# A change to a kernel

A Trainium2 kernel in raw Bass. Each change is traced through the code before it is run; then its result is given, and at the end why.

## The inputs

From the reference program:

~~~python
kernel_name = 'mk_gnn_preln_d4_gnn_r16_1cbc2b'
~~~

The reference program's inputs, by name, type and shape:

~~~text
x: float32 [3125, 160]
src: int32 [103125]
dst: int32 [103125]
edge_attr_12: float32 [103125, 12]
edge_attr_16: float32 [103125, 16]
edge_attr_32: float32 [103125, 32]
edge_attr_4: float32 [103125, 4]
node_vec1: float32 [3125, 1]
L0_gnn_W_sc0: float32 [64, 64]
L0_gnn_W_sc1: float32 [32, 32]
L0_gnn_W_l1_0: float32 [64, 64]
L0_gnn_W_l1_1: float32 [32, 32]
L0_gnn_W_fc1: float32 [12, 100]
L0_gnn_W_fc2: float32 [100, 192]
L0_gnn_W_l2_0: float32 [96, 64]
L0_gnn_W_l2_1: float32 [96, 32]
L1_gnn_W1: float32 [64, 8, 64]
L1_gnn_W2: float32 [32, 8, 64]
L1_gnn_W3: float32 [64, 8, 32]
L1_gnn_W4: float32 [32, 8, 32]
L1_gnn_Wm: float32 [160, 160]
L1_gnn_bm: float32 [160]
L1_gnn_Wu: float32 [320, 160]
L1_gnn_bu: float32 [160]
L2_gnn_Wm_ss: float32 [64, 64]
L2_gnn_Wm_vv: float32 [32, 64]
L2_gnn_Wm_sv: float32 [64, 32]
L2_gnn_Wm_vs: float32 [32, 32]
L2_gnn_Lm_s: float32 [64, 64]
L2_gnn_Lm_v: float32 [32, 32]
L2_gnn_Wu_ss: float32 [64, 64, 64]
L2_gnn_Wu_vv: float32 [32, 32, 64]
L2_gnn_Wu_sv: float32 [64, 32, 32]
L2_gnn_Wu_vs: float32 [32, 64, 32]
L2_gnn_Lu_s: float32 [64, 64]
L2_gnn_Lu_v: float32 [32, 32]
L3_gnn_gamma_s: float32 [64]
L3_gnn_beta_s: float32 [64]
L3_gnn_gamma_v: float32 [32]
L3_gnn_Ws_src: float32 [64, 64]
L3_gnn_Wv_src: float32 [32, 32]
L3_gnn_Ws_dst: float32 [64, 64]
L3_gnn_Wv_dst: float32 [32, 32]
L3_gnn_W_rbf: float32 [16, 224]
L3_gnn_W_alpha: float32 [96, 64]
L3_gnn_alpha_dot: float32 [1, 4, 16]
L3_gnn_Ws_val: float32 [96, 64]
L3_gnn_Wv_val: float32 [128, 32]
L3_gnn_Wg: float32 [64, 32]
L3_gnn_w2_ss: float32 [64]
L3_gnn_w2_sv: float32 [64]
L3_gnn_w2_vs: float32 [32]
L3_gnn_w2_vv0: float32 [32]
L3_gnn_w2_vv1: float32 [32]
L3_gnn_Ws_vlin: float32 [96, 64]
L3_gnn_Wv_vlin: float32 [128, 32]
L3_gnn_Wps: float32 [64, 64]
L3_gnn_Wpv: float32 [32, 32]
~~~

## The kernel

This version passes the check below. Parts that the changes do not touch are left out, as marked.

~~~python
import itertools
from contextlib import ExitStack
import numpy as np
import concourse.bass as bass
from concourse import mybir
ALU = mybir.AluOpType
ACT = mybir.ActivationFunctionType
AX = mybir.AxisListType
F32 = mybir.dt.float32
F16 = mybir.dt.float16
I32 = mybir.dt.int32
U32 = mybir.dt.uint32
P = 128
N = 3125
E = 103125
D = 160
CS, CV = 64, 32
NB = -(-N // P)
NP = NB * P
LN_EPS = 1e-5
TPC = 28
# ... lines 22 to 27 left out
G = 8
BINS_D = NB
FINE = P // G
BINS_S = NB * FINE
ALL_D = BINS_D + 1
ALL_S = BINS_S + 1
BINS = ALL_S + ALL_D
ALL_C = NB + 1
QUAD = 4
PAIR = 2
# ... lines 38 to 48 stand in the diff
PW = PAIR * WORDS_D
S_DST, S_NODE, S_LOC, S_E4, S_E32 = 0, 1, 2, 3, 7
WORDS_S = 39
# ... lines 52 to 64 left out
class Steps:
    def __init__(self, eng, sem, per=0, base=0):
        self.eng, self.sem, self.per, self.base, self.turn, self.k = eng, sem, per, base, None, 0
    def begin(self, turn):
        self.turn, self.k = turn, 0
    def done(self, ins):
        ins.then_inc(self.sem, 1)
        self.k += 1
        return self.k
    def value(self, k):
        return self.base + k if self.turn is None else self.turn * self.per + (self.base + k)
    def after(self, k=None):
        self.eng.wait_ge(self.sem, self.value(self.k if k is None else k))
    def link(self, ins):
        self.done(ins)
        self.after()
    def end(self):
        assert self.turn is None or self.k == self.per, (self.k, self.per)
def free(ap, *dims):
    return bass.AP(ap.tensor, ap.offset, [list(ap.ap[0])] + [list(d) for d in dims])
def by_part(v, axis_i):
    return v[..., CS + axis_i:D:3]
def stage_setup(nc, A, K):
    with ExitStack() as ctx:
        sb = lambda n, s, d=F32: ctx.enter_context(nc.sbuf_tensor(n, s, d))
        sem = ctx.enter_context(Semaphores(nc))
        raw = sb("x_raw", [P, NB, D])
        x_in, x_padded, dve_steps, iota_done = sem("x_in"), sem("x_padded"), sem("dve_steps"), sem("iota_done")
        last = N - (NB - 1) * P
# ... lines 94 to 116 left out
                v.done(nc.vector.tensor_copy(K["slot_f"][:, :], K["slot_i"][:, :]))
# ... lines 118 to 127 left out
                v.done(nc.vector.tensor_copy(K["X"][:, :, 0:CS], raw[:, :, 0:CS]))
                for i in range(3):
                    v.done(nc.vector.tensor_copy(K["X"][:, :, CS + CV * i:CS + CV * (i + 1)], by_part(raw, i)))
                v.after()
def stage_sort(nc, A, K, first_layer):
    with ExitStack() as ctx:
        sb = lambda n, s, d=F32: ctx.enter_context(nc.sbuf_tensor(n, s, d))
        sem = ctx.enter_context(Semaphores(nc))
# ... lines 136 to 143 left out
        hots = sb("onehots", [P, TPC, BINS], F16)
        chunk_keys = sb("chunk_keys", [P, 2, TPC])
# ... lines 146 to 152 stand in the diff
        ea32 = sb("ea32", [P, 2, TPC, 32])
        row_d = sb("row_d", [P, 2, TPC, WORDS_D])
        row_s = sb("row_s", [P, 2, TPC, WORDS_S])
# ... lines 156 to 158 left out
        HI = -(-ALL_S // LO)
        assert HI * LO == ALL_C * FINE
        ROW = LO + ALL_D
        setup = ctx.enter_context(ExitStack())
        setup_sb = lambda n, s, d=F32: setup.enter_context(nc.sbuf_tensor(n, s, d))
        total = setup_sb("total", [P, BINS])
# ... lines 165 to 171 stand in the diff
        zero_h = setup_sb("zero_h", [P, ROW], F16)
        PAD_R = 54
        spread_i = setup_sb("spread_rows_i", [P, PAD_R], I32)
        pad_d, pad_s = setup_sb("pad_rows_d", [P, PAD_R, WORDS_D]), setup_sb("pad_rows_s", [P, PAD_R, WORDS_S])
# ... lines 176 to 178 left out
        table, row_of = setup_sb("hist_table", [HI + 1, ROW]), setup_sb("hist_row_of", [HI + 1, HI + 1, P])
        rank = ctx.enter_context(nc.psum_tensor("rank", [P, 2, SETS, 512], F32))
        counts, hist = rank[0:HI + 1, 0, 0, :], rank[:, 0, 1, :]
        RS, RD = slice(0, ALL_S), slice(ALL_S, BINS)
# ... lines 183 to 185 left out
        bins_out, cleared, zeros_written, spread = sem("bins_out"), sem("cleared"), sem("zeros_written"), sem("spread")
        with nc.Block() as block:
            @block.sync
            def _(sp):
                sp.wait_ge(keys_padded, 2)
                for name, tile in (("src", src), ("dst", dst)):
                    a = A[name]
                    sp.dma_start(tile[:, 0:NCH - 1, :], a[0:(NCH - 1) * CHUNK].rearrange("(c p t) -> p c t", p=P, t=TPC)).then_inc(keys_in, 16)
                    at = (NCH - 1) * CHUNK
                    sp.dma_start(tile[0:TAIL_P, NCH - 1, :], a[at:at + TAIL_P * TPC].rearrange("(p t) -> p t", t=TPC)).then_inc(keys_in, 16)
# ... lines 196 to 204 stand in the diff
                nc.vector.memset(src[:, NCH - 1, :], BINS_S * G).then_inc(keys_padded, 1)
                nc.vector.memset(dst[:, NCH - 1, :], BINS_D * P).then_inc(keys_padded, 1)
# ... lines 207 to 218 left out
                sG, sP = G.bit_length() - 1, P.bit_length() - 1
# ... lines 220 to 243 left out
                nc.vector.memset(junk[:, 2, 0:1], 0.0).then_inc(keys_ready, 1)
# ... lines 245 to 259 left out
                nc.vector.tensor_copy(table[:, :], counts[:, 0:ROW]).then_inc(hist_copied, 1)
                dve.wait_ge(hist_done, 1)
                sQ = (PAIR * P).bit_length() - 1
# ... lines 263 to 276 stand in the diff
                v.link(nc.vector.tensor_copy(rows_c, coarse_i[:, :]))
                v.link(nc.vector.tensor_scalar(rows_c, rows_c, float(PAIR), None, ALU.mult))
# ... lines 279 to 291 stand in the diff
                v.done(nc.vector.tensor_scalar(start_i[:, 1, :], start_i[:, 0, :], P - 1, None, ALU.bitwise_and))
# ... lines 293 to 298 stand in the diff
                v.done(nc.vector.tensor_copy(ends_h[CV:2 * CV, 0, RS], start_i[CV:2 * CV, 1, :]))
                v.link(nc.vector.tensor_scalar(last_i[:, 1, :], last_i[:, 0, :], P - 1, None, ALU.bitwise_and))
# ... lines 301 to 317 stand in the diff
            def _(pool):
                nc.gpsimd.iota(spread_i[:, :], pattern=[[N // PAD_R, PAD_R]], base=0, channel_multiplier=0).then_inc(spread, 1)
            @block.tensor
            def _(pe):
# ... lines 322 to 336 left out
                nc.tensor.matmul(hist[:, HI * LO:HI * LO + ALL_D], row_of[:, HI, :], table[:, LO:ROW], start=True, stop=True).then_inc(hist_done, 1)
            @block.scalar
            def _(act):
# ... lines 340 to 342 left out
                for buf, pad, words in ((K["rows_d"], pad_d, WORDS_D), (K["rows_s"], pad_s, WORDS_S)):
                    flat = buf.rearrange("(p r) w -> p (r w)", p=P)
                    total, most = flat.shape[1], PAD_R * words
# ... lines 346 to 351 left out
        with ExitStack() as ctx2:
# ... lines 353 to 355 left out
            rows_built, keyed, hot, ranked, placed, pos_ready, pool_seen, pe_seen, sent = (
# ... lines 357 to 365 left out
            with nc.Block() as block:
# ... lines 367 to 384 left out
                def _(act):
                    act.sem_inc(rows_built, 2)
                    def rows(c, k, loaded):
                        act.wait_ge(sent, c + 1)
                        act.wait_ge(attr_in[k], loaded)
                        cols = bass.ds(c * TPC, TPC)
# ... lines 391 to 485 left out
                            for o, rows_, tile in ((0, K["rows_s"], row_s), (1, K["rows_d"], row_d)):
# ... lines 487 to 497 left out
def consts(nc, ctx, A):
    sb = lambda n, s, d=F32: ctx.enter_context(nc.sbuf_tensor(n, s, d))
    K = {
        "X": sb("x_nodes", [P, NB, D]), "z": sb("node_attr", [P, NB]), "ident": sb("ident", [P, P]),
# ... lines 502 to 505 left out
        "rows_d": nc.dram_tensor("rows_by_dst", [ROWS_D, WORDS_D], F32).ap(),
        "rows_s": nc.dram_tensor("rows_by_src", [ROWS_S, WORDS_S], F32).ap(),
        "table0": nc.dram_tensor("node_table0", [NP, D], F32).ap(),
        "table1": nc.dram_tensor("node_table1", [NP, D + 1], F32).ap(),
        "table2": nc.dram_tensor("node_table2", [NP, D + CV], F32).ap(),
# ... lines 511 to 517 stand in the diff
    return K
def stage_norm(nc, K, H, tag, clear, load):
    with ExitStack() as ctx:
        sb = lambda n, s, d=F32: ctx.enter_context(nc.sbuf_tensor(tag + "_" + n, s, d))
        sem = ctx.enter_context(Semaphores(nc))
# ... lines 523 to 526 left out
        with nc.Block() as block:
            @block.vector
            def _(dve):
# ... lines 530 to 532 left out
                v.link(nc.vector.tensor_reduce(mean[:, :], K["X"][:, :, :], AX.X, ALU.add))
                v.link(nc.vector.tensor_scalar(mean[:, :], mean[:, :], 1.0 / D, None, ALU.mult))
                v.link(nc.vector.tensor_tensor(centred[:, :, :], K["X"][:, :, :], over(mean), ALU.subtract))
                v.link(nc.vector.tensor_tensor(square[:, :, :], centred[:, :, :], centred[:, :, :], ALU.mult))
                nc.vector.tensor_reduce(var[:, :], square[:, :, :], AX.X, ALU.add).then_inc(var_ready, 1)
# ... lines 538 to 547 left out
def stage_project(nc, K, H, W1, W2, scale, first, second, tag):
    dests = (first,) if second is None else (first, second)
    with ExitStack() as ctx:
        sb = lambda n, s, d=F32: ctx.enter_context(nc.sbuf_tensor(tag + "_" + n, s, d))
        sem = ctx.enter_context(Semaphores(nc))
# ... lines 553 to 557 left out
        turned, copied, projected, stored = (sem(n) for n in ("turned", "copied", "projected", "stored"))
# ... lines 559 to 599 left out
def stage_layer0(nc, A, K):
# ... lines 601 to 605 left out
    AHEAD = 4
    QUADS = -(-QUADS_D // AHEAD) * AHEAD
    with ExitStack() as ctx:
        sb = lambda n, s, d=F32: ctx.enter_context(nc.sbuf_tensor("l0_" + n, s, d))
        sem = ctx.enter_context(Semaphores(nc))
        fc1, fc2 = sb("fc1", [PW, PAIR, RN]), sb("fc2", [RN, WN])
        l2_0, l2_1 = sb("l2_0", [MS, CS]), sb("l2_1_by_axis", [P, 3, 3 * CV])
        bins = sb("pair_bins", [1, 10 * P // PAIR], I32)
        def node_tables(ctx2, rank):
            sbi = lambda n, s, d=F32: ctx2.enter_context(nc.sbuf_tensor("l0_" + n, s, d))
# ... lines 616 to 622 left out
                semi(n) for n in ("w_in", "w_clear", "steps", "var_ready", "std_ready", "weights_ready", "turned", "copied", "projected", "stored", "tab_out"))
# ... lines 624 to 626 left out
                def load(to, name, rows=slice(None)):
                    sp.dma_start(to, A[name][rows, :]).then_inc(w_in, 16)
# ... lines 629 to 654 left out
                v.link(nc.vector.tensor_reduce(mean[:, :], K["X"][:, :, :], AX.X, ALU.add))
                v.link(nc.vector.tensor_scalar(mean[:, :], mean[:, :], 1.0 / D, None, ALU.mult))
                v.link(nc.vector.tensor_tensor(H[:, :, :], K["X"][:, :, :], over(mean), ALU.subtract))
# ... lines 658 to 713 left out
        pay = [sb(f"edge_rows{k}", [P, QUAD, WORDS_D]) for k in range(AHEAD)]
        xg = [sb(f"source_rows{k}", [P, QUAD, D]) for k in range(AHEAD)]
        pay_t, hid = sb("edge_rows_turned", [PW, QUAD // PAIR, P]), sb("hidden", [RN, QUAD * P])
        HALVES = QUAD // PAIR
# ... lines 718 to 760 left out
                    def copy(n):
                        act.wait_ge(turned, n)
                        nc.scalar.copy(pay_t[:, :, :].rearrange("p h e -> p (h e)"), p_turn[0:PW, 0:QUAD // PAIR * P]).then_inc(turn_copied, 1)
# ... lines 764 to 875 left out
        with ExitStack() as inner:
            sbi = lambda n, s, d=F32: inner.enter_context(nc.sbuf_tensor("l0_" + n, s, d))
# ... lines 878 to 926 left out
        raw = ctx.enter_context(nc.sbuf_tensor("x_out", [P, NB, D], F32))
        sem = ctx.enter_context(Semaphores(nc))
        ready, written = sem("x_ready"), sem("x_written")
        last = N - (NB - 1) * P
# ... lines 931 to 933 left out
                nc.vector.tensor_copy(raw[:, :, 0:CS], K["X"][:, :, 0:CS])
                for i in range(3):
                    ins = nc.vector.tensor_copy(by_part(raw, i), K["X"][:, :, CS + CV * i:CS + CV * (i + 1)])
# ... lines 937 to 946 left out
        sem = ctx.enter_context(Semaphores(nc))
# ... lines 948 to 954 left out
                nc.vector.tensor_tensor(K["X"][:, :, :], K["X"][:, :, :], H[:, :, :], ALU.add).then_inc(x_done, 1)
# ... lines 956 to 964 left out
        sem = ctx.enter_context(Semaphores(nc))
# ... lines 966 to 981 left out
                nc.vector.tensor_tensor(K["X"][:, :, :], K["X"][:, :, :], H[:, :, :], ALU.add).then_inc(taken, 1)
# ... lines 983 to 992 left out
        sb = lambda n, s, d=F32: ctx.enter_context(nc.sbuf_tensor(tag + "_" + n, s, d))
        sem = ctx.enter_context(Semaphores(nc))
# ... lines 995 to 1018 left out
def stage_back_halves(nc, K, H, u_s, u_v, tag):
    with ExitStack() as ctx:
        sb = lambda n, s, d=F32: ctx.enter_context(nc.sbuf_tensor(tag + "_" + n, s, d))
        sem = ctx.enter_context(Semaphores(nc))
# ... lines 1023 to 1026 left out
        def blocks(eng, step):
# ... lines 1028 to 1031 left out
        with nc.Block() as block:
# ... lines 1033 to 1052 left out
            def _(dve):
# ... lines 1054 to 1063 left out
                else:
                    nc.vector.tensor_tensor(K["X"][:, :, :], K["X"][:, :, :], H[:, :, :], ALU.add).then_inc(x_added, 1)
# ... lines 1066 to 1072 stand in the diff
    RING = 4
    PO = 2
    share = lambda q: slice((q - 1) * len(products) // (QB - 1), q * len(products) // (QB - 1))
    with ExitStack() as ctx:
# ... lines 1077 to 1126 stand in the diff
                    hot = eh[r][:, :, channels, :]
                    nc.vector.tensor_tensor(hot, free(K["iota_f"][:, 1:2], [0, QUAD], [1, G]),
# ... lines 1129 to 1135 stand in the diff
                    for s in range(QUAD):
                        j = QUAD * q + s
                        at = dve.snap(regs[s], min_val=0, max_val=(BINS_S - 1) * G)
                        dve.wait_ge(added, it * BATCH_S + (j + 1))
                        o_s, o_v = acc_s[:, bass.ds(at, G)], acc_v[:, bass.ds(at, G)]
                        nc.vector.tensor_tensor(o_s, o_s, c_s[k][0:acc_s.shape[0], j * G:(j + 1) * G], ALU.add)
                        nc.vector.tensor_tensor(o_v, o_v, c_v[k][0:acc_v.shape[0], j * G:(j + 1) * G], ALU.add).then_inc(added, 1)
                dve.sem_inc(built, QB)
# ... lines 1144 to 1149 left out
                nc.vector.memset(acc_v[:, :], 0.0).then_inc(added, 1)
# ... lines 1151 to 1160 left out
                for k in range(2):
                    dve.wait_ge(contracted, ITERS + k + 1)
# ... lines 1163 to 1165 left out
            def _(pe):
# ... lines 1167 to 1173 left out
                pe.sem_inc(outer, QB)
                pe.wait_ge(cleared, 1)
                pe.sem_inc(contracted, 1)
                with pe.Fori(0, ITERS // 2) as i:
                    for k in range(2):
                        it = 2 * i + k
# ... lines 1180 to 1186 stand in the diff
                                for rows, col, n, lhs, rhs in outers[0]:
                                    nc.tensor.matmul(p_o[rows, q % PO, s, col:col + n], lhs(xg[q][:, s, :]), rhs(eh[q % RING][:, s, :, :]), start=True, stop=True, skip_group_check=True)
# ... lines 1189 to 1191 left out
                            ins.then_inc(outer, 1)
                            if q == 0:
                                continue
                            if q == 1:
                                pe.wait_ge(evacuated, it * QB + PO)
                                pe.sem_inc(pe_seen, 1)
                                pe.wait_ge(added, it * BATCH_S + 1)
                                pe.sem_inc(pe_seen, 1)
                            ins = contract(1 - k, share(q))
                        ins.then_inc(contracted, 1)
                pe.wait_ge(evacuated, ITERS * QB + PO)
                pe.sem_inc(pe_seen, 1)
                pe.wait_ge(added, ITERS * BATCH_S + 1)
                pe.sem_inc(pe_seen, 1)
# ... lines 1206 to 1220 stand in the diff
        sb = lambda n, s, d=F32: ctx.enter_context(nc.sbuf_tensor(tag + "_" + n, s, d))
        sem = ctx.enter_context(Semaphores(nc))
        bank = lambda n: [ctx.enter_context(nc.psum_tensor(f"{tag}_{n}{k}", [P, 512], F32)) for k in range(2)]
        H = sb("h_again", [P, NB, D])
# ... lines 1225 to 1230 left out
        turned, copied, updated, added = (sem(n) for n in ("turned", "copied", "updated", "added"))
        ident = K["ident"]
        with nc.Block() as block:
            @block.sync
            def _(sp):
                sp.dma_start(H[:, :, :], table.rearrange("(b p) f -> p b f", p=P)[:, :, 0:D]).then_inc(h_loaded, 16)
# ... lines 1237 to 1272 left out
            def _(act):
# ... lines 1274 to 1279 left out
                for b in range(NB):
# ... lines 1281 to 1285 left out
                    nc.scalar.copy(ht2[k][0:RH, :], turn[k][0:RH, P:2 * P]).then_inc(copied, 1)
            @block.vector
            def _(dve):
# ... lines 1289 to 1291 left out
                for b in range(NB):
                    dve.wait_ge(updated, b + 1)
                    nc.vector.tensor_tensor(K["X"][:, b, :], out[b % 2][:, 0:D], K["X"][:, b, :], ALU.add).then_inc(added, 1)
                dve.wait_ge(added, NB)
def stage_layer1(nc, A, K):
    NS = 8
    R2, RT = 2.0 ** -0.5, 3.0 ** -0.5
    with ExitStack() as ctx:
# ... lines 1300 to 1306 stand in the diff
            HALF = NS // 2
# ... lines 1308 to 1315 stand in the diff
            LAST = slice(3 * CV, P)
            def clear(dve):
                nc.vector.memset(bins[0:1, 0:2 * BATCH_S], 0)
                nc.vector.memset(xv_v[:, :, :], 0.0)
                nc.vector.memset(one[:, :], 0.0).then_inc(w_clear, 1)
            def load_weights(sp):
                sp.wait_ge(w_clear, 1)
                def load(to, of, **kw):
                    sp.dma_start(to, of, **kw).then_inc(w_in, 16)
# ... lines 1325 to 1327 left out
                    load(xs_v[t * CS:(t + 1) * CS, :, :], W3[:, t * HALF:(t + 1) * HALF, :])
                for i in range(3):
# ... lines 1330 to 1336 stand in the diff
                load(raw[0][S0, :], Wu[0:CS, :])
                for i, to in enumerate((raw[0][V0, :], raw[0][V1, :], raw[1][0:CV, :])):
# ... lines 1339 to 1343 left out
                load(raw[1][CV:CV + 1, :], bu.rearrange("(o f) -> o f", o=1))
            def scale_weights(dve):
                dve.wait_ge(w_clear, 1)
# ... lines 1347 to 1353 stand in the diff
                scaled(xs_s[:, :, :], f1)
                scaled(xs_v[:, :, :], f1)
                scaled(xv_v[:, :, :], f4)
                scaled(xv_s[:, :, :], f2)
                for a, b in zip(raw, wu):
                    v.done(nc.vector.tensor_copy(b[:, 0:CS], a[:, 0:CS]))
                    for i in range(3):
# ... lines 1361 to 1367 stand in the diff
            A_, EV, ES = 0, 2 * NS, 3 * NS
            scalars = lambda x: x[:, 0:CS]
            half = lambda t: lambda e: free(e[:, t * HALF, 0:1], [NS * G, 4], [1, HALF * G])
            axis = lambda i: lambda x: x[:, CS + CV * i:CS + CV * (i + 1)]
# ... lines 1372 to 1375 left out
            outers = [wide, narrow]
            ALL_V = slice(0, 3 * CV)
            products = []
# ... lines 1379 to 1382 left out
            to_scalar += [(xv_s[:, b, :], ALL_V, EV + b) for b in range(NS)]
            PAIRS = len(to_scalar) // 2
            for n in range(PAIRS):
# ... lines 1386 to 1392 stand in the diff
    QUADS = PAIRS_S // HALVES
    ITERS = QUADS // AHEAD
    UW = 512 - D
    with ExitStack() as ctx:
        sb = lambda n, s, d=F32: ctx.enter_context(nc.sbuf_tensor(tag + "_" + n, s, d))
        sem = ctx.enter_context(Semaphores(nc))
        pay = [sb(f"edge_rows{k}", [P, QUAD, WORDS_S]) for k in range(AHEAD)]
        xg = [sb(f"node_rows{k}", [P, QUAD, D + CV]) for k in range(AHEAD)]
# ... lines 1401 to 1403 left out
        pay_in, xg_in = [sem(f"pay_in{k}") for k in range(AHEAD)], [sem(f"xg_in{k}") for k in range(AHEAD)]
        built, scaled, summed, added, pool_seen, pe_seen, sp_seen = (
            sem(n) for n in ("built", "scaled", "summed", "added", "pool_seen", "pe_seen", "sp_seen"))
        assert LEAD_C == BANKS * HALVES and QUADS % AHEAD == 0 and QUADS * QUAD * P <= ROWS_S
        with nc.Block() as block:
# ... lines 1409 to 1459 left out
            def _(dve):
                regs = [dve.alloc_register(f"l2_bin{h}") for h in range(AHEAD * HALVES)]
# ... lines 1462 to 1498 left out
        sb = lambda n, s, d=F32: ctx.enter_context(nc.sbuf_tensor(tag + "_" + n, s, d))
        ps = lambda n: [ctx.enter_context(nc.psum_tensor(f"{tag}_{n}{k}", [P, 512], F32)) for k in range(2)]
        sem = ctx.enter_context(Semaphores(nc))
        turned_sb = [sb(f"sums_turned{k}", [P, 512]) for k in range(2)]
        p_t, p_o = ps("p_turn"), ps("p_projected")
        turned, copied, projected, taken, written = (sem(n) for n in ("turned", "copied", "projected", "taken", "written"))
# ... lines 1505 to 1545 left out
def stage_layer2(nc, A, K):
    R3, R8, R32 = 3.0 ** -0.5, CS ** -0.5, CV ** -0.5
    with ExitStack() as ctx:
        sb = lambda n, s, d=F32: ctx.enter_context(nc.sbuf_tensor("l2_" + n, s, d))
        sem = ctx.enter_context(Semaphores(nc))
        with ExitStack() as inner:
            sbi = lambda n, s, d=F32: inner.enter_context(nc.sbuf_tensor("l2_" + n, s, d))
            bins = sbi("pair_bins", [1, LEAD_C + 10 * P // PAIR], I32)
            w_all = sbi("w_all", [P, 4, D])
            w_in, w_clear, w_steps = sem("w_in"), sem("w_clear"), sem("w_steps")
            with ExitStack() as early:
                sbe = lambda n, s, d=F32: early.enter_context(nc.sbuf_tensor("l2_" + n, s, d))
                H = sbe("h2", [P, NB, D])
# ... lines 1559 to 1565 left out
                    def load(to, of, **kw):
                        sp.dma_start(to, of, **kw).then_inc(w_in, 16)
# ... lines 1568 to 1600 left out
        with ExitStack() as inner:
            sbi = lambda n, s, d=F32: inner.enter_context(nc.sbuf_tensor("l2_" + n, s, d))
# ... lines 1603 to 1685 left out
                    def load(to, of):
                        act.dma_start(to, of).then_inc(w_in, 16)
# ... lines 1688 to 1810 left out
        sb = lambda n, s, d=F32: ctx.enter_context(nc.sbuf_tensor("l3e_" + n, s, d))
        sem = ctx.enter_context(Semaphores(nc))
# ... lines 1813 to 1858 left out
    LEAD, BIN_PAIRS = 3, 10 * P // PAIR
    with ExitStack() as ctx:
        sb = lambda n, s, d=F32: ctx.enter_context(nc.sbuf_tensor("l3_" + n, s, d))
        sem = ctx.enter_context(Semaphores(nc))
        H = sb("h", [P, NB, D])
# ... lines 1864 to 1867 left out
        bins = sb("pair_bins", [1, LEAD + BIN_PAIRS], I32)
# ... lines 1869 to 1883 left out
                sem(n) for n in ("w_in", "gains_in", "w_clear", "w_steps", "w_loaded", "w_turned", "w_copied", "gated"))
# ... lines 1885 to 1892 left out
            def load(sp, to, of, **kw):
                n_loads.append(1)
                sp.dma_start(to, of, **kw).then_inc(w_in, 16)
# ... lines 1896 to 2051 left out
                    def load(it, u):
                        for n in rows_readers:
                            sp.wait_ge(m[n], value(n, it, u, -3))
                            sp.sem_inc(m["sp_seen"], 1)
                        r = (it * TURN + u) * (PAIR * P)
                        sp.dma_start(pay[u][:, :, 0:WORDS_D], K["rows_d"][bass.ds(r, PAIR * P), :].rearrange("(s p) w -> p s w", p=P)).then_inc(pay_in[u], 16)
# ... lines 2058 to 2066 left out
                        pool.sem_inc(m["pool_seen"], 1)
                    def gather(u, loaded):
                        pool.wait_ge(pay_in[u], loaded)
                        pool.sem_inc(m["pool_seen"], 1)
                        for s in range(PAIR):
                            pool.indirect_dma_start(xg[u][:, s, :], None, K["table0"],
                                                    bass.IndirectOffsetOnAxis(ap=pay[u][:, s, D_SRC:D_SRC + 1].bitcast(U32), axis=0)).then_inc(xg_in[u], 16)
# ... lines 2074 to 2098 left out
                            pool.sem_inc(m["pool_seen"], 1)
                            v.link(nc.gpsimd.tensor_copy(a3[:, :, 1, :], rest[:, :, 0, :]))
                            v.link(TT(rest[:, :, 1, :], rest[:, :, 0, :], a3[:, :, 1, :], ALU.subtract))
                            pool.sem_inc(m["pool_seen"], 1)
# ... lines 2103 to 2397 left out
                        v.link(nc.vector.tensor_tensor(K["X"][:, :, :], K["X"][:, :, :], t_[:, :, :], ALU.add))
def build(nc, A, out):
    with ExitStack() as ctx:
        K = consts(nc, ctx, A)
# ... lines 2402 to 2420 left out
~~~

## The check

Each version is built for the chip and then run in the instruction-level simulator with its race detector on. The run must end, and the outputs must be finite and agree with the reference within bounds. A version can fail by a data race, a semaphore race, a deadlock, NaN or inf, wrong values, a read of memory that it has not written, or a refusal by the build. The simulator fills memory that was never written with NaN and refuses most reads of bytes that still belong to an earlier tile. The race detector takes semaphore waits and drains, with what follows from them, as order. Queue order serves between TensorE's matmuls and transposes, except in the row-tile case below; on another engine it does not order a compute instruction's write after an earlier compute instruction's read, whatever the distance. It also counts as data races, when nothing orders them, two engines on one PSUM bank and 32-partition quadrant, reads included; two matmuls from different row tiles of one tiling mode into one bank and quadrant; and two Pool instructions in which different Q7 cores both read or both write the same 16 partitions, the cores being counted from each operand's start partition. A wait on an engine's compute instruction covers its earlier compute instructions. Most reads of SBUF or PSUM bytes last written under another tensor's name are refused, padding included.

## Change 1, to the kernel above

~~~diff
--- before.py
+++ after.py
@@ -38,11 +38,16 @@
 QUADS_D = -(-((E + BINS_D * (PAIR * P - 1)) // (PAIR * P)) // (QUAD // PAIR))
 SLOTS_D = QUADS_D * QUAD
 BATCH_S = 32
-SLOTS_S = -(-((E + -(-N // G) * (P - 1)) // P) // (2 * BATCH_S)) * (2 * BATCH_S)
 PADS = -(-(NT * P - E) // P) + 1
 ROWS_D = (SLOTS_D + max(PADS, 6 * QUAD)) * P
 LEAD_C = 8
 PAIRS_S = -(-((E + NB * (PAIR * P - 1)) // (PAIR * P)) // 8) * 8
+TILES_S = PAIRS_S * PAIR
+RING_S = 8
+GROUPS_S = TILES_S // QUAD
+GROUP_COLS = -(-GROUPS_S // P)
+SLOTS_S = -(-((E + NB * (P - 1)) // P + NB * (FINE - 1)) // (2 * BATCH_S)) * (2 * BATCH_S)
+assert GROUPS_S % RING_S == 0 and SLOTS_S <= 10 * P
 ROWS_S = (PAIRS_S * PAIR + max(PADS, QUAD) + 1) * P
 D_SRC, D_LOC, D_E4, D_AGAIN, D_E12, D_E16 = 0, 1, 2, 6, 8, 20
 WORDS_D = 36
@@ -146,7 +151,7 @@
         ends_h = sb("first_and_last_rows", [2 * CV, 2, BINS], F16)
         junk = sb("junk", [P, SETS, BINS], F16)
         bin_f = sb("bin_f", [P, 40])
-        bin_i = sb("bin_i", [P, 40], I32)
+        bin_i = sb("bin_i", [P, 50 + GROUP_COLS], I32)
         ea4 = sb("ea4", [P, 2, TPC, 4])
         ea12 = sb("ea12", [P, 2, TPC, 12])
         ea16 = sb("ea16", [P, 2, TPC, 16])
@@ -165,7 +170,9 @@
         slots_i = setup_sb("slots_i", [P, BINS], I32)
         slots = setup_sb("slots", [P, BINS])
         upto = setup_sb("upto", [P, BINS])
-        counts_s, rows_to, row_step = setup_sb("bin_counts", [P, ALL_C, FINE]), setup_sb("rows_upto", [P, ALL_C * FINE]), setup_sb("row_step", [P, ALL_S])
+        counts_s, rows_to = setup_sb("bin_counts", [P, ALL_C, FINE]), setup_sb("rows_upto", [P, ALL_C * FINE])
+        first_tile, tile_step = setup_sb("first_tile", [P, ALL_S]), setup_sb("tile_step", [P, BINS_S])
+        group_end, group_f = setup_sb("group_end", [P, GROUP_COLS]), setup_sb("pairs_upto_group", [P, GROUP_COLS])
         start_i = setup_sb("start_rows_i", [P, 2, ALL_S], I32)
         coarse, coarse_i = setup_sb("coarse_counts", [P, 3, ALL_C]), setup_sb("coarse_rows_i", [P, ALL_C], I32)
         last_f, last_i = setup_sb("last_rows", [P, BINS]), setup_sb("last_rows_i", [P, 2, BINS], I32)
@@ -196,9 +203,9 @@
                     sp.dma_start(tile[TAIL_P:TAIL_P + 1, NCH - 1, 0:TAIL_R], a[at + TAIL_P * TPC:E].rearrange("(p t) -> p t", p=1)).then_inc(keys_in, 16)
                 sp.wait_ge(keys_ready, 2)
                 sp.dma_start(K["bins_s"].rearrange("(c p) -> p c", p=P), bin_i[:, 0:10], allow_slow_non_contiguous=True).then_inc(bins_out, 16)
-                for n, at in (("bins_d", 10), ("rows_at", 20), ("bins_c", 30)):
-                    sp.dma_start(K[n].rearrange("(c p) -> p c", p=P), bin_i[:, at:at + 10], allow_slow_non_contiguous=True).then_inc(bins_out, 16)
-                sp.wait_ge(bins_out, 64)
+                for n, at, cols in (("bins_d", 10, 10), ("ring_at", 20, 10), ("bins_c", 30, 10), ("ready_at", 40, 10), ("free_at", 50, GROUP_COLS)):
+                    sp.dma_start(K[n].rearrange("(c p) -> p c", p=P), bin_i[:, at:at + cols], allow_slow_non_contiguous=True).then_inc(bins_out, 16)
+                sp.wait_ge(bins_out, 96)
             @block.vector
             def _(dve):
                 v = Steps(dve, dve_steps)
@@ -263,14 +270,12 @@
                 fine = lambda t: t[:, :, :].rearrange("p c f -> p (c f)")
                 n_c, rows_c, upto_c = (coarse[:, k, :] for k in range(3))
                 v.done(nc.vector.tensor_copy(fine(counts_s), hist[:, 0:ALL_C * FINE]))
-                v.done(nc.vector.tensor_scalar(slots_i[:, RS], hist[:, RS], float(P - 1), None, ALU.add))
                 v.link(nc.vector.tensor_scalar(slots_i[:, RD], hist[:, HI * LO:HI * LO + ALL_D], float(PAIR * P - 1), None, ALU.add))
-                v.done(nc.vector.tensor_scalar(slots_i[:, RS], slots_i[:, RS], sP, None, ALU.arith_shift_right))
                 v.done(nc.vector.tensor_scalar(slots_i[:, RD], slots_i[:, RD], sQ, None, ALU.arith_shift_right))
                 v.done(nc.vector.tensor_reduce(n_c, counts_s[:, :, :], AX.X, ALU.add))
                 v.done(nc.vector.memset(total[:, :], 0.0))
                 v.after()
-                v.done(nc.vector.tensor_copy(slots[:, :], slots_i[:, :]))
+                v.done(nc.vector.tensor_copy(slots[:, RD], slots_i[:, RD]))
                 v.link(nc.vector.tensor_scalar(coarse_i[:, :], n_c, float(PAIR * P - 1), None, ALU.add))
                 v.done(nc.vector.tensor_scalar(slots[:, RD], slots[:, RD], float(PAIR), None, ALU.mult))
                 v.link(nc.vector.tensor_scalar(coarse_i[:, :], coarse_i[:, :], sQ, None, ALU.arith_shift_right))
@@ -279,13 +284,11 @@
                 v.link(nc.vector.tensor_tensor_scan(upto_c, rows_c, total[:, 0:ALL_C], 0.0, ALU.add, ALU.add))
                 v.link(nc.vector.scalar_tensor_tensor(rows_c, rows_c, float(P), n_c, ALU.mult, ALU.subtract))
                 v.link(nc.vector.tensor_tensor(counts_s[:, :, FINE - 1], counts_s[:, :, FINE - 1], rows_c, ALU.add))
-                v.done(nc.vector.tensor_tensor_scan(upto[:, RS], slots[:, RS], total[:, RS], 0.0, ALU.add, ALU.add))
                 v.done(nc.vector.tensor_tensor_scan(upto[:, RD], slots[:, RD], total[:, RD], 0.0, ALU.add, ALU.add))
                 v.link(nc.vector.tensor_tensor_scan(rows_to[:, 0:ALL_S], fine(counts_s)[:, 0:ALL_S], total[:, RS], 0.0, ALU.add, ALU.add))
                 v.done(nc.vector.tensor_tensor(start_i[:, 0, :], rows_to[:, 0:ALL_S], fine(counts_s)[:, 0:ALL_S], ALU.subtract))
                 v.done(nc.vector.tensor_tensor(last_f[:, RS], rows_to[:, 0:ALL_S], fine(counts_s)[:, 0:ALL_S], ALU.subtract))
                 v.done(nc.vector.tensor_tensor(last_f[:, RD], upto[:, RD], slots[:, RD], ALU.subtract))
-                v.done(nc.vector.scalar_tensor_tensor(row_step[:, :], slots[:, RS], -float(P), fine(counts_s)[:, 0:ALL_S], ALU.mult, ALU.add))
                 v.done(nc.vector.memset(ends_h[CV:2 * CV, 0, RD], 0.0))
                 v.done(nc.vector.tensor_tensor(ends_h[0:CV, 0, RD], upto[0:CV, RD], slots[0:CV, RD], ALU.subtract))
                 v.after()
@@ -293,6 +296,7 @@
                 v.done(nc.vector.tensor_tensor(last_f[:, RS], last_f[:, RS], hist[:, RS], ALU.add))
                 v.done(nc.vector.scalar_tensor_tensor(last_f[:, RD], last_f[:, RD], float(P), hist[:, HI * LO:HI * LO + ALL_D], ALU.mult, ALU.add))
                 v.after()
+                v.done(nc.vector.tensor_scalar(slots_i[:, RS], last_f[:, RS], float(P - 1), None, ALU.add))
                 v.done(nc.vector.tensor_scalar(start_i[:, 0, :], start_i[:, 0, :], sP, None, ALU.arith_shift_right))
                 v.link(nc.vector.tensor_scalar(last_i[:, 0, :], last_f[:, :], -1.0, None, ALU.add))
                 v.done(nc.vector.tensor_copy(ends_h[0:CV, 0, RS], start_i[0:CV, 0, :]))
@@ -301,17 +305,37 @@
                 v.done(nc.vector.tensor_copy(ends_h[CV:2 * CV, 1, :], last_i[CV:2 * CV, 1, :]))
                 v.link(nc.vector.tensor_scalar(last_i[:, 0, :], last_i[:, 0, :], sP, None, ALU.arith_shift_right))
                 v.done(nc.vector.tensor_copy(ends_h[0:CV, 1, :], last_i[0:CV, 0, :]))
+                v.done(nc.vector.tensor_copy(first_tile[:, :], start_i[:, 0, :]))
+                v.link(nc.vector.tensor_scalar(slots_i[:, RS], slots_i[:, RS], sP, None, ALU.arith_shift_right))
+                v.link(nc.vector.tensor_copy(slots[:, RS], slots_i[:, RS]))
+                v.link(nc.vector.tensor_tensor(slots[:, RS], slots[:, RS], first_tile[:, :], ALU.subtract))
+                v.link(nc.vector.tensor_tensor(slots[:, RS], slots[:, RS], hist[:, RS], ALU.min))
+                v.done(nc.vector.tensor_tensor_scan(upto[:, RS], slots[:, RS], total[:, RS], 0.0, ALU.add, ALU.add))
+                v.link(nc.vector.tensor_tensor(tile_step[:, :], first_tile[:, 1:ALL_S], first_tile[:, 0:BINS_S], ALU.subtract))
+                v.link(nc.vector.tensor_tensor(tile_step[:, :], tile_step[:, :], slots[:, 0:BINS_S], ALU.subtract))
+                v.link(nc.vector.tensor_scalar(group_end[:, :], K["slot_f"][:, 0:GROUP_COLS], float(QUAD), float(QUAD - QUAD * RING_S), ALU.mult, ALU.add))
+                for c in range(GROUP_COLS):
+                    v.link(nc.vector.tensor_scalar(last_f[:, RS], first_tile[:, :], -1.0, group_end[:, c:c + 1], ALU.mult, ALU.add))
+                    v.link(nc.vector.scalar_tensor_tensor(last_f[:, RS], last_f[:, RS], 0.0, slots[:, RS], ALU.max, ALU.min))
+                    v.link(nc.vector.tensor_reduce(group_f[:, c:c + 1], last_f[:, 0:BINS_S], AX.X, ALU.add))
+                v.link(nc.vector.tensor_scalar(bin_i[:, 50:50 + GROUP_COLS], group_f[:, :], float(QUAD - 1), None, ALU.add))
+                v.link(nc.vector.tensor_scalar(bin_i[:, 50:50 + GROUP_COLS], bin_i[:, 50:50 + GROUP_COLS], QUAD.bit_length() - 1, None, ALU.arith_shift_right))
+                v.done(nc.vector.tensor_scalar(bin_i[:, 50:50 + GROUP_COLS], bin_i[:, 50:50 + GROUP_COLS], 1.0, None, ALU.add))
                 for c in range(10):
                     slot = K["slot_f"][:, c:c + 1]
                     v.done(nc.vector.tensor_scalar(junk[:, 0, 0:BINS_S], upto[:, 0:BINS_S], slot, None, ALU.is_le, ALU.add, accum_out=bin_f[:, c:c + 1]))
                     v.done(nc.vector.tensor_scalar(junk[:, 1, 0:BINS_D], upto[:, ALL_S:ALL_S + BINS_D], slot, None, ALU.is_le, ALU.add, accum_out=bin_f[:, 10 + c:11 + c]))
                     v.link(nc.vector.tensor_scalar(junk[:, 2, 0:NB], upto_c[:, 0:NB], slot, None, ALU.is_le, ALU.add, accum_out=bin_f[:, 30 + c:31 + c]))
-                    v.link(nc.vector.tensor_tensor_reduce(junk[:, 3, 0:BINS_S], junk[:, 0, 0:BINS_S], row_step[:, 0:BINS_S], 1.0, 0.0, ALU.mult, ALU.add, bin_f[:, 20 + c:21 + c]))
-                v.link(nc.vector.scalar_tensor_tensor(bin_f[:, 20:30], K["slot_f"][:, 0:10], float(P), bin_f[:, 20:30], ALU.mult, ALU.add))
+                    v.link(nc.vector.tensor_tensor_reduce(junk[:, 3, 0:BINS_S], junk[:, 0, 0:BINS_S], tile_step[:, :], 1.0, 0.0, ALU.mult, ALU.add, bin_f[:, 20 + c:21 + c]))
+                v.link(nc.vector.tensor_tensor(bin_f[:, 20:30], K["slot_f"][:, 0:10], bin_f[:, 20:30], ALU.add))
                 v.done(nc.vector.tensor_scalar(bin_i[:, 0:10], bin_f[:, 0:10], float(BINS_S - 1), float(G), ALU.min, ALU.mult))
                 v.done(nc.vector.tensor_scalar(bin_i[:, 10:20], bin_f[:, 10:20], float(BINS_D - 1), None, ALU.min))
-                v.done(nc.vector.tensor_scalar(bin_i[:, 20:30], bin_f[:, 20:30], float(ROWS_S - P), None, ALU.min))
+                v.done(nc.vector.tensor_scalar(bin_i[:, 20:30], bin_f[:, 20:30], float(TILES_S - 1), None, ALU.min))
                 v.done(nc.vector.tensor_scalar(bin_i[:, 30:40], bin_f[:, 30:40], float(NB - 1), None, ALU.min))
+                v.after()
+                v.link(nc.vector.tensor_scalar(bin_i[:, 40:50], bin_i[:, 20:30], QUAD.bit_length() - 1, None, ALU.arith_shift_right))
+                v.done(nc.vector.tensor_scalar(bin_i[:, 40:50], bin_i[:, 40:50], float(1 + RING_S), None, ALU.add))
+                v.done(nc.vector.tensor_scalar(bin_i[:, 20:30], bin_i[:, 20:30], QUAD * RING_S - 1, None, ALU.bitwise_and))
                 v.after()
                 nc.vector.memset(junk[:, 2, 0:1], 0.0).then_inc(keys_ready, 1)
             @block.gpsimd
@@ -511,7 +535,9 @@
         "h_turned": nc.dram_tensor("h_turned_l2", [D, NP], F32).ap(),
         "a_turned": nc.dram_tensor("sums_turned_l2", [D, NP], F32).ap(),
         "bins_s": nc.dram_tensor("node_of_window", [10 * P], I32).ap(),
-        "rows_at": nc.dram_tensor("row_of_window", [10 * P], I32).ap(),
+        "ring_at": nc.dram_tensor("ring_tile_of_pair", [10 * P], I32).ap(),
+        "ready_at": nc.dram_tensor("groups_for_pair", [10 * P], I32).ap(),
+        "free_at": nc.dram_tensor("quads_for_group", [GROUP_COLS * P], I32).ap(),
         "bins_c": nc.dram_tensor("bin_of_slot_s", [10 * P], I32).ap(),
         "bins_d": nc.dram_tensor("bin_of_slot_d", [10 * P], I32).ap(),
     }
@@ -1066,7 +1092,7 @@
                     dve.wait_ge(x_added, 1)
                 dve.sem_inc(x_done, 2)
                 blocks(dve, add)
-def stage_node_sums(nc, K, table, bins, rows_at, base, acc_s, acc_v, edge_col, channels, blocks, outers, products, tag):
+def stage_node_sums(nc, K, table, bins, ring_at, ready_at, free_at, base, acc_s, acc_v, edge_col, channels, blocks, outers, products, tag):
     CH = channels + 1
     ITERS = SLOTS_S // BATCH_S
     QB = BATCH_S // QUAD
@@ -1077,50 +1103,62 @@
         sb = lambda n, s, d=F32: ctx.enter_context(nc.sbuf_tensor(tag + "_" + n, s, d))
         ps = lambda n, s: ctx.enter_context(nc.psum_tensor(tag + "_" + n, s, F32))
         sem = ctx.enter_context(Semaphores(nc))
-        pay = [sb(f"edge_rows{q}", [P, QUAD, WORDS_S]) for q in range(QB)]
-        xg = [sb(f"node_rows{q}", [P, QUAD, D + 1]) for q in range(QB)]
+        XW = D + 1
+        RW = XW + WORDS_S
+        ring = sb("tile_rows", [P, RING_S * QUAD, RW])
+        xp = [sb(f"pair_rows{q}", [P, QUAD, RW]) for q in range(QB)]
+        xg, pay = [t[:, :, 0:XW] for t in xp], [t[:, :, XW:RW] for t in xp]
         eh = [sb(f"edge_by_node{r}", [P, QUAD, CH, G]) for r in range(RING)]
         loc = [sb(f"node_in_window{r}", [P, QUAD]) for r in range(RING)]
         z = [sb(f"outer{k}", [P, blocks, BATCH_S, G]) for k in range(2)]
         p_o = ps("p_outer", [P, PO, QUAD, 256])
         c_s, c_v = [ps(f"p_sums_s{k}", [P, 512]) for k in range(2)], [ps(f"p_sums_v{k}", [P, 512]) for k in range(2)]
-        pay_in = [sem(f"pay_in{q}") for q in range(QB)]
-        xg_in = [sem(f"xg_in{q}") for q in range(QB)]
+        pay_in = [sem(f"pay_in{r}") for r in range(RING_S)]
+        xg_in = [sem(f"xg_in{r}") for r in range(RING_S)]
+        ready, copied, act_seen = sem("ready"), sem("copied"), sem("act_seen")
+        LEAD = QB - 2
         cleared, built, outer, evacuated, contracted, added, pool_seen, loc_done, hot_done, pe_seen, sp_seen = (
             sem(n) for n in ("cleared", "built", "outer", "evacuated", "contracted", "added", "pool_seen", "loc_done", "hot_done", "pe_seen", "sp_seen"))
         with nc.Block() as block:
             @block.sync
             def _(sp):
-                regs = [sp.alloc_register(f"s_row{channels}_{s}") for s in range(QUAD)]
-                with sp.Fori(0, ITERS) as it:
-                    for q in range(QB):
-                        sp.reg_load(regs, rows_at[0:1, bass.ds(it * BATCH_S + QUAD * q, QUAD)])
-                        sp.wait_ge(built, it * QB + (q + 1))
+                with sp.Fori(0, GROUPS_S // RING_S) as it:
+                    for r in range(RING_S):
+                        g = it * RING_S + r
+                        free_now = sp.value_load(free_at[0:1, bass.ds(g, 1)], min_val=1, max_val=SLOTS_S // QUAD + 1)
+                        sp.wait_ge(copied, free_now)
                         sp.sem_inc(sp_seen, 1)
-                        sp.wait_ge(outer, it * QB + (q + 1))
+                        sp.wait_ge(ready, g + 1)
                         sp.sem_inc(sp_seen, 1)
-                        for s in range(QUAD):
-                            at = sp.snap(regs[s], min_val=0, max_val=ROWS_S - P)
-                            sp.dma_start(pay[q][:, s, :], K["rows_s"][bass.ds(at, P), :]).then_inc(pay_in[q], 16)
+                        sp.dma_start(ring[:, r * QUAD:(r + 1) * QUAD, XW:RW], K["rows_s"][bass.ds(g * (QUAD * P), QUAD * P), :].rearrange("(s p) w -> p s w", p=P)).then_inc(pay_in[r], 16)
             @block.gpsimd
             def _(pool):
-                with pool.Fori(0, ITERS) as it:
-                    for q in range(QB):
-                        pool.wait_ge(pay_in[q], it * (16 * QUAD) + 16 * QUAD)
-                        pool.sem_inc(pool_seen, 1)
-                        pool.wait_ge(outer, it * QB + (q + 1))
-                        pool.sem_inc(pool_seen, 1)
-                        for s in range(QUAD):
-                            pool.indirect_dma_start(xg[q][:, s, :], None, table,
-                                                    bass.IndirectOffsetOnAxis(ap=pay[q][:, s, S_DST:S_DST + 1].bitcast(U32), axis=0)).then_inc(xg_in[q], 16)
-                for q in range(QB):
-                    pool.wait_ge(xg_in[q], 16 * QUAD * ITERS)
+                def gather(it, r):
+                    pool.wait_ge(pay_in[r], it * 16 + 16)
+                    pool.sem_inc(pool_seen, 1)
+                    for t in range(r * QUAD, (r + 1) * QUAD):
+                        pool.indirect_dma_start(ring[:, t, 0:XW], None, table,
+                                                bass.IndirectOffsetOnAxis(ap=ring[:, t, XW + S_DST:XW + S_DST + 1].bitcast(U32), axis=0)).then_inc(xg_in[r], 16)
+                def landed(it, r):
+                    pool.wait_ge(xg_in[r], it * (16 * QUAD) + 16 * QUAD)
+                    pool.sem_inc(ready, 1)
+                last = GROUPS_S // RING_S - 1
+                pool.sem_inc(ready, RING_S)
+                gather(0, 0)
+                with pool.Fori(0, last) as it:
+                    for r in range(RING_S):
+                        gather(it + (r + 1) // RING_S, (r + 1) % RING_S)
+                        landed(it, r)
+                for r in range(RING_S):
+                    if r + 1 < RING_S:
+                        gather(last, r + 1)
+                    landed(last, r)
             @block.vector
             def _(dve):
                 regs = [dve.alloc_register(f"s_bin{channels}_{s}") for s in range(QUAD)]
                 def build(it, q):
                     r = q % RING
-                    dve.wait_ge(pay_in[q], it * (16 * QUAD) + 16 * QUAD)
+                    dve.wait_ge(copied, it * QB + (q + 2))
                     nc.vector.tensor_tensor(loc[r][:, :], pay[q][:, :, S_NODE], base[:, bass.ds(it * BATCH_S + QUAD * q, QUAD)], ALU.subtract).then_inc(loc_done, 1)
                     dve.wait_ge(outer, it * QB + (q + 1 + QB - RING))
                     dve.wait_ge(loc_done, it * QB + (q + 1))
@@ -1129,7 +1167,7 @@
                                             free(loc[r][:, 0:1], [1, QUAD], [0, G]), ALU.is_equal).then_inc(hot_done, 1)
                     dve.wait_ge(hot_done, it * QB + (q + 1))
                     nc.vector.tensor_tensor(eh[r][:, :, 0:channels, :],
-                                            free(pay[q][:, 0, edge_col:edge_col + 1], [WORDS_S, QUAD], [1, channels], [0, G]),
+                                            free(pay[q][:, 0, edge_col:edge_col + 1], [RW, QUAD], [1, channels], [0, G]),
                                             free(hot, [CH * G, QUAD], [0, channels], [1, G]), ALU.mult).then_inc(built, 1)
                 def add(it, q, k):
                     dve.reg_load(regs, bins[0:1, bass.ds(it * BATCH_S + QUAD * q, QUAD)])
@@ -1180,7 +1218,7 @@
                         for q in range(QB):
                             pe.wait_ge(built, it * QB + (QB + q + 1))
                             pe.sem_inc(pe_seen, 1)
-                            pe.wait_ge(xg_in[q], it * (16 * QUAD) + 16 * QUAD)
+                            pe.wait_ge(copied, it * QB + (q + 2))
                             pe.sem_inc(pe_seen, 1)
                             pe.wait_ge(evacuated, it * QB + (q + 1))
                             for s in range(QUAD):
@@ -1206,15 +1244,31 @@
                 contract(1, slice(None)).then_inc(contracted, 1)
             @block.scalar
             def _(act):
+                regs = [act.alloc_register(f"s_tile{channels}_{s}") for s in range(QUAD)]
+                def copy(quad, q):
+                    act.reg_load(regs, ring_at[0:1, bass.ds(quad * QUAD, QUAD)])
+                    landed = act.value_load(ready_at[0:1, bass.ds(quad, 1)], min_val=1, max_val=GROUPS_S + RING_S)
+                    act.wait_ge(ready, landed)
+                    for s in range(QUAD):
+                        at = act.snap(regs[s], min_val=0, max_val=RING_S * QUAD - 1)
+                        ins = nc.scalar.copy(xp[q][:, s:s + 1, :], ring[:, bass.ds(at, 1), :])
+                    ins.then_inc(copied, 1)
                 act.sem_inc(evacuated, PO)
+                act.sem_inc(copied, 1)
+                for q in range(LEAD):
+                    copy(q, q)
                 with act.Fori(0, ITERS // 2) as i:
                     for k in range(2):
                         it = 2 * i + k
-                        act.wait_ge(contracted, it + 1)
                         for q in range(QB):
                             act.wait_ge(outer, it * QB + (QB + q + 1))
+                            act.sem_inc(act_seen, 1)
+                            if q == 0:
+                                act.wait_ge(contracted, it + 1)
+                                act.sem_inc(act_seen, 1)
                             nc.scalar.copy(z[k][:, :, QUAD * q:QUAD * (q + 1), :].rearrange("p c s n -> p s c n"),
                                            p_o[:, q % PO, :, :].rearrange("p s (c n) -> p s c n", n=G)).then_inc(evacuated, 1)
+                            copy(it * QB + (q + LEAD), (q + LEAD) % QB)
 def stage_update(nc, K, table, acc_s, acc_v, wm_s, wm_v, wu, tag):
     RS, RV, RH = 2 * CS, 3 * CV + 1, D - P
     with ExitStack() as ctx:
@@ -1300,7 +1354,6 @@
         sb = lambda n, s, d=F32: ctx.enter_context(nc.sbuf_tensor("l1_" + n, s, d))
         sem = ctx.enter_context(Semaphores(nc))
         wm_s, wm_v = sb("wm_s", [CS, D]), sb("wm_v", [3 * CV + 1, D])
-        raw = [sb("wu_h1", [P, D]), sb("wu_h2", [CV + 1, D]), sb("wu_a1", [P, D]), sb("wu_a2", [CV, D])]
         wu = [sb("wu_h1p", [P, D]), sb("wu_h2p", [CV + 1, D]), sb("wu_a1p", [P, D]), sb("wu_a2p", [CV, D])]
         with ExitStack() as inner:
             sbi = lambda n, s, d=F32: inner.enter_context(nc.sbuf_tensor("l1_" + n, s, d))
@@ -1308,8 +1361,9 @@
             xs_s, xs_v = sbi("w_xs_to_s", [P, HALF, CS]), sbi("w_xs_to_v", [P, HALF, CV])
             xv_v, xv_s = sbi("w_xv_to_v", [3 * CV, NS, 3 * CV]), sbi("w_xv_to_s", [3 * CV, NS, CS])
             one, ones = sbi("keep_count", [P, CV]), sbi("ones", [P, CV])
-            bins, rows_at = sbi("bins", [1, 2 * BATCH_S + 10 * P], I32), sbi("rows_at", [1, 10 * P], I32)
-            base_i, base = sbi("window_nodes_i", [P, 10 * P], I32), sbi("window_nodes", [P, 10 * P])
+            bins, ring_at = sbi("bins", [1, 2 * BATCH_S + 10 * P], I32), sbi("ring_at", [1, 10 * P], I32)
+            ready_at, free_at = sbi("ready_at", [1, 10 * P // QUAD], I32), sbi("free_at", [1, GROUP_COLS * P], I32)
+            base = sbi("window_nodes", [P, 10 * P])
             w_in, w_clear, w_steps = sem("w_in"), sem("w_clear"), sem("w_steps")
             S0, V0, V1 = slice(0, CS), slice(CS, CS + CV), slice(CS + CV, P)
             V = [slice(CV * i, CV * (i + 1)) for i in range(3)]
@@ -1330,7 +1384,9 @@
                     load(xv_v[V[i], :, V[i]], W4)
                     load(xv_s[V[i], :, :], W2)
                 load(bins[0:1, 2 * BATCH_S:], K["bins_s"].rearrange("(o n) -> o n", o=1))
-                load(rows_at[0:1, :], K["rows_at"].rearrange("(o n) -> o n", o=1))
+                load(ring_at[0:1, :], K["ring_at"].rearrange("(o n) -> o n", o=1))
+                load(ready_at[0:1, :], K["ready_at"].rearrange("(o n s) -> o s n", o=1, s=QUAD)[:, QUAD - 1, :], allow_slow_non_contiguous=True)
+                load(free_at[0:1, :], K["free_at"].rearrange("(o n) -> o n", o=1))
                 load(base_i[:, :], bass.AP(K["bins_s"].tensor, K["bins_s"].offset, [[0, P], [1, 10 * P]]))
                 Wm, Wu, bm, bu = A["L1_gnn_Wm"], A["L1_gnn_Wu"], A["L1_gnn_bm"], A["L1_gnn_bu"]
                 load(wm_s[:, :], Wm[0:CS, :])
@@ -1347,7 +1403,7 @@
                 v = Steps(dve, w_steps)
                 v.done(nc.vector.memset(one[3 * CV:3 * CV + 1, 0:1], 1.0))
                 v.done(nc.vector.memset(ones[:, :], 1.0))
-                dve.wait_ge(w_in, 16 * 25)
+                dve.wait_ge(w_in, 16 * 27)
                 v.done(nc.vector.tensor_copy(base[:, :], base_i[:, :]))
                 scaled = lambda ap, f: v.done(nc.vector.tensor_scalar(ap, ap, float(f), None, ALU.mult))
                 f1, f2, f4 = R2 * (CS * NS) ** -0.5, R2 * RT * (CV * NS) ** -0.5, R2 * (CV * NS) ** -0.5
@@ -1361,7 +1417,10 @@
                         v.done(nc.vector.tensor_copy(b[:, CS + CV * i:CS + CV * (i + 1)], a[:, CS + i:D:3]))
                 v.after()
             with ExitStack() as early:
-                H = early.enter_context(nc.sbuf_tensor("l1_h1", [P, NB, D], F32))
+                sbe = lambda n, s, d=F32: early.enter_context(nc.sbuf_tensor("l1_" + n, s, d))
+                H = sbe("h1", [P, NB, D])
+                base_i = sbe("window_nodes_i", [P, 10 * P], I32)
+                raw = [sbe("wu_h1", [P, D]), sbe("wu_h2", [CV + 1, D]), sbe("wu_a1", [P, D]), sbe("wu_a2", [CV, D])]
                 stage_norm(nc, K, H, "l1n", clear, load_weights)
                 stage_table(nc, K, H, K["table1"], "l1t", scale_weights)
             acc_s, acc_v = sbi("sums_s", [P, NP]), sbi("sums_v", [3 * CV + 1, NP])
@@ -1386,7 +1445,7 @@
                 products.append([(0, slice(h * CS, (h + 1) * CS), *to_scalar[2 * n + h], n == 0, n == PAIRS - 1) for h in range(2)])
             for b in range(NS):
                 products.append([(1, ALL_V, xv_v[:, b, :], ALL_V, ES + b, False, b == NS - 1)])
-            stage_node_sums(nc, K, K["table1"], bins, rows_at, base, acc_s, acc_v, S_E32, 4 * NS, 4 * NS, outers, products, "l1s")
+            stage_node_sums(nc, K, K["table1"], bins, ring_at, ready_at, free_at, base, acc_s, acc_v, S_E32, 4 * NS, 4 * NS, outers, products, "l1s")
             stage_update(nc, K, K["table1"], acc_s, acc_v, wm_s, wm_v, wu, "l1u")
 def stage_pair_sums(nc, K, table, bins, acc, tag):
     AHEAD, RING, BANKS, HALVES = 12, 6, 4, QUAD // PAIR
~~~

### Trace

1. Hunks in order.
- Constants: `TILES_S`, `RING_S = 8`, `GROUPS_S`, `GROUP_COLS`, a new `SLOTS_S`.
- `bin_i` widens to `50 + GROUP_COLS`; `row_step` gives way to `first_tile`, `tile_step`, `group_end`, `group_f`.
- Six table stores; the `bins_out` wait becomes 96.
- Sort on VectorE: `slots[:, RS]` now counts tiles a bin touches; columns 20:30 (ring tile), 40:50 (`ready_at`), 50: (`free_at`).
- DRAM: `ring_at`, `ready_at`, `free_at` replace `rows_at`.
- `stage_node_sums`: `ring`, `xp`; semaphores `ready`, `copied`, `act_seen`; SP loads groups, Pool gathers, ScalarE copies ring tiles to `xp`; VectorE and TensorE wait on `copied`.
- `stage_layer1`: `raw`, `base_i` move to `early`; two more loads; `w_in` 16*27.

2. Constants. NB = 25, FINE = 16, BINS_S = 400. PAIRS_S: (103125+6375)//256 = 427, rounded to 432. TILES_S = 864, GROUPS_S = 216 = 27*8, GROUP_COLS = 2. SLOTS_S: 106300//128 = 830, +375 = 1205, rounded to 1216 ≤ 1280. ITERS = 38, QB = 8, LEAD = 6. The last group ends at row 864*128, inside ROWS_S. ScalarE's highest quad is 37*8+7+6 = 309 < 320 entries of `ready_at`; `ring_at` index 1239 < 1280. Counts: 1+5 stores = 96; 25−1+3 = 27 loads. `group_end` for group g is 4g+4−32 if `slot_f[p, c]` is c*128+p, as the `(c p) -> p c` stores imply; its iota line is left out.

3. Sort ordering on VectorE. `slots_i[:, RS]` is written by a `done` followed by the `link` on `last_i`, before its shift. `first_tile` is covered by the next `link`; the scan into `upto[:, RS]` by the `link` on `tile_step`. The loop's rewrite of `last_f[:, RS]` follows linked readers. After the second-last `v.after()`: the `link` shift reads 20:30 and writes 40:50, and its wait precedes the `bitwise_and` on 20:30. `v.after()` then precedes `keys_ready`. `hist` is the single PSUM input of the `min`. All 52 columns of `bin_i` are written.

4. Tables. A slot in bin b gets tile = slot + Σ(first[b'+1] − first[b'] − slots[b']) over finished bins = first[b] + slot − upto[b−1], correct and nondecreasing. `ready_at` = tile>>2 + 9, taken for the last slot of a quad; maximum 215+9 = 224 = `GROUPS_S + RING_S`. `free_at[g]` = ceil(pairs on tiles below 4(g−7) / 4) + 1, that is, every quad reading group g−8 or earlier has been copied. For g ≤ 7 it is 1, met by `act.sem_inc(copied, 1)`. Maximum 1205 pairs gives 303 ≤ 305.

5. `ready` and `copied` values. `ready` = 8 at start, 9+g after `landed` of group g. SP's `wait_ge(ready, g + 1)` for g = 8 needs 9, group 0 landed: the gathers reading its index column are done before the slot is reloaded. `copied` = 1 + quads copied; the wait `it * QB + (q + 2)` names quad it*8+q. The increment sits on the last of four copies, which covers the earlier ones. Pool's gather into `ring[:, t, 0:XW]` follows `pay_in[r]`, which follows SP's wait on `copied`.

6. Can `xp` be overwritten early? `copy(n+6)` writes `xp[(q+6)%8]`, last used by quad n−2. ScalarE has just waited on `outer ≥ it*QB + QB+q+1`, matmuls of quad n done; TensorE waited `built ≥ QB+n+1` before them, so VectorE's reads of quad n−2 are ordered too. The prologue writes `xp[0..5]` fresh.

7. Liveness in the real region. `landed(g)` comes after `gather(g+1)`, which needs load g+1, which needs quads reading groups up to g−7 copied. A quad whose last tile lies in group g has its four tiles within a few tiles; padding per coarse bin is below 256 rows, so one skipped tile at most. Such a quad does not read group g−7, and earlier quads wait on lower groups. No cycle forms there.

8. The tail: do padding slots conflict with the ring? Let T be the first tile of the sentinel bin 400 and S the real slots. For slot ≥ S, tile = T + slot − S, clamped to 863. Expected padding is about 128 rows per coarse bin: T ≈ (103125+3200)/128 ≈ 830. S ≈ 806 + 13 + 372 − few empty ≈ 1185. Slots run to 1239: tile up to about 885, so from slot about S+33 = 1218 the clamp to 863 applies. `group_f` sums only `0:BINS_S`, so `free_at` never counts padding slots; it tops out at ceil(S/4)+1.

9. Follow the padding quads. A padding quad reads tiles of group h ≥ T/4 ≈ 207 after `ready ≥ h+9`. Its slot is reloaded by group h+8 if h+8 ≤ 215, so only h ≤ 207, that is T ≤ 831. If T ≤ 831, load h+8 waits for `free_at` ≈ ceil(S/4)+1, covering only quads with a real slot. With T = 830, tiles 830, 831 (group 207) are read by slots S, S+1. If S is a multiple of 4 or S%4 = 3, a pure padding quad reads group 207 while load 215 waits only for earlier quads: an unordered read against a DMA write. With T = 828 or lower, four or more such slots exist and one pure padding quad always reads a reloaded slot. With T ≥ 832 nothing is reloaded. T is even: T = 2·Σceil(n_c/256). Blocks 0–23 hold about 128*33 = 4224 = 16.5*256 edges. With random sources σ ≈ 65, so nearly all round to 17 pairs (above 4352 about 2.4%, at or below 4096 about 2.4%). The last block has 53 nodes, about 1749 ± 42 edges, 7 pairs (above 1792, 8, about 15%). Sum ≈ 24*17+7 = 415, T = 830; T = 832 or 828 occurs with one deviation.

10. Weighing the case T = 830. Slots S, S+1 lie in the last real quad when S%4 is 1 or 2, then no race; for 0 or 3 a padding quad reads tile 830 or 831. Its `ready` wait is on its last tile, at most 833 (group 208, `ready ≥ 217`). Load 215 needs `ready ≥ 216` and `copied` up to the previous quad. The padding copy increments `copied` later, and SP never waits for that value; ScalarE does not wait for group 215. Neither side orders the other. Rough odds: T = 830 about 45% with half racing, T ≤ 828 about 25% all racing, T ≥ 832 about 30% clean: near one half. The edge data is not printed.

11. Remaining places. Padding tiles 830–863: their row contents come in part from pad fills in left-out lines; whether `S_NODE` there excludes them cannot be traced. `raw` and `base_i` are closure names defined before `stage_norm` runs the loads. Space per partition: `ring` 32*200*4 = 25600 bytes, `xp` 25600 against the old 25600, less 5120+2560 moved and `rows_at` replaced by 5120+1280+1024; `z` 65536, `eh` 16896, accumulators 25600; the visible total is near 185 KiB, below the 208 KiB of the Trainium skill's SBUF page. SP waits on `copied` and `ready` values are monotone and each has one incrementing engine.

12. Forecast. No fault is certain on every input. The steady state closes by `free_at` and `wait_ge(ready, g + 1)`. The riskiest access is ScalarE's `ring[:, bass.ds(at, 1), :]` read for padding quads, which `free_at` leaves uncounted; it races with the final reloads in about half of plausible inputs. The other half must also clear the unseen pad contents, so the data race ranks first by a narrow margin.

Verdict before the run: it fails with a data race (chance of passing: 45 in 100).

### Result

The version failed with a data race.

~~~text
RaceCondition: Single-core race (core 0)
READ(l1s_tile_rows) without proper synchronization with prior op WRITE(l1s_tile_rows) that updates pay_in7_10 to 432, but this READ only waited on pay_in7_10 >= 416 since its last clear or decrement (219 increments before that are not counted). The prior op is SDMA packets on HWDGE queue of SP (qSPDynamicHW) engines 0,1,2,3,4,5,6,7,8,9,10,11,12,13,14,15 (#619 on engine 0).
Prior Instruction I-4000 :  SP DMACopy out=[dt.float32@l1s_tile_rows_set+5761:[[6400, 128], [200, 4], [1, 39]], R64[SP_bcreg0_lo:SP_bcreg0_hi]] in=[dt.float32@rows_by_src_set:R[SP_tmp_3998][[39, 128], [4992, 4], [1, 39]], R64[SP_bcreg0_lo:SP_bcreg0_hi]] queue=qSPDynamicHW mode=Copy oob_is_err=True cce_op=AluOpType.bypass single_packet=False ant_dge_precooked=True  update:S[pay_in7_10]+=16
Current Instruction I-7201 : ACT TensorCopy out=[dt.float32@l1s_pair_rows7_set:[[800, 128], [1, 200]]] in=[dt.float32@l1s_tile_rows_set:R[Activation_tmp_7206][[6400, 128], [1, 200]]] 
~~~

## Trying a fix

Steps 9 and 10 found this. `pay_in7_10` at 432 = 16*27 is group 215's load, at 416 group 207's; offset 5761 = 28*200+161 is ring slot 7. `l1s_pair_rows7_set` is ScalarE's copy of a padding quad, which the sum over `last_f[:, 0:BINS_S]` leaves out of `free_at`.

~~~diff
--- before.py
+++ after.py
@@ -315,8 +315,9 @@
                 v.link(nc.vector.tensor_tensor(tile_step[:, :], tile_step[:, :], slots[:, 0:BINS_S], ALU.subtract))
                 v.link(nc.vector.tensor_scalar(group_end[:, :], K["slot_f"][:, 0:GROUP_COLS], float(QUAD), float(QUAD - QUAD * RING_S), ALU.mult, ALU.add))
+                v.link(nc.vector.memset(slots[:, BINS_S:ALL_S], float(10 * P)))
                 for c in range(GROUP_COLS):
                     v.link(nc.vector.tensor_scalar(last_f[:, RS], first_tile[:, :], -1.0, group_end[:, c:c + 1], ALU.mult, ALU.add))
                     v.link(nc.vector.scalar_tensor_tensor(last_f[:, RS], last_f[:, RS], 0.0, slots[:, RS], ALU.max, ALU.min))
-                    v.link(nc.vector.tensor_reduce(group_f[:, c:c + 1], last_f[:, 0:BINS_S], AX.X, ALU.add))
+                    v.link(nc.vector.tensor_reduce(group_f[:, c:c + 1], last_f[:, RS], AX.X, ALU.add))
                 v.link(nc.vector.tensor_scalar(bin_i[:, 50:50 + GROUP_COLS], group_f[:, :], float(QUAD - 1), None, ALU.add))
                 v.link(nc.vector.tensor_scalar(bin_i[:, 50:50 + GROUP_COLS], bin_i[:, 50:50 + GROUP_COLS], QUAD.bit_length() - 1, None, ALU.arith_shift_right))
~~~

The sentinel bin now adds max(4(g-7) - T, 0) pairs, exactly the padding slots on tiles about to be reloaded, so load 215 waits for their copies. Since S ≤ T + 375, `free_at` stays at or below ceil(1207/4)+1 = 303, under 305 and the 311 that `copied` reaches. A quad touching group 207 ends in group 208 and needs only `ready` 217, so no deadlock forms. The unseen pad contents and values remain the main risk. Chance of passing: 77 in 100.

The patched version passed the check.

The pass confirms that `free_at` missed the padding slots; the `memset` and the wider sum were tried only together, and not on a chip. The patch cures the fault for the check, giving up only the overlap of the last loads with those padding copies. No other printed place computes a release count. "A quad touching group 207 ends in group 208" is too strict: one may end in 207 and needs `ready` 216.

## Why change 1 failed

By the check's rule, only semaphore waits or drains, with what follows from them, order a DMA write against an engine's read. The old kernel had no ring: each quad, padding or not, had its own loads behind `built` and `outer`, so nothing had to be counted.

A chip is likely unharmed: padding slots add into columns 3192–3199, beyond N = 3125.

On a chip. Only the checker objects to this; by the code and the pages no harm to the result on a chip follows (not run).

The trace in hindsight. Steps 8 to 10 decided it, naming the pair exactly: group 207 against load 215.

Step 10, "its last tile, at most 833": for T = 830 and S%4 = 3 the quad reads 831–834. The group is still 208. Step 4's "every quad reading group g−8 or earlier has been copied" is false for all-padding quads; step 8 corrects it.

Step 11, "near 185 KiB": the printed tiles sum to at least 204580 bytes, about 200 KiB, still under 208.

T, S and the odds in steps 8 to 10 were guesses about unprinted edge data; the failing run settles T ≤ 830. Step 2 rested on the left-out iota line, and step 11 on the left-out pad fills. In the patched version padding slots still read the tiles from T on, so its pass shows both adequate for this input in the simulator. The trace named no second fault, and none showed.

To carry over. When a ring slot's release count is computed from real entries only, follow the padding iterations too. Check which slot each one reads and which wait orders that read against the last refills, including the quad that mixes real and padding entries.
